# Pool-engine ordering of the set-up writes to the three key stacks, and the tensor engine's wait on them

A Trainium2 kernel in raw Bass, reviewed for correctness before it was run.

## The reference

~~~python
import numpy as np
import jax
import jax.numpy as jnp
def _softmax(x, axis=-1):
    return jax.nn.softmax(x, axis=axis)
def _gelu(x):
    return jax.nn.gelu(x, approximate=True)
def _silu(x):
    return jax.nn.silu(x)
def _sigmoid(x):
    return jax.nn.sigmoid(x)
def _layernorm(x, axis=-1, eps=1e-05):
    m = jnp.mean(x, axis=axis, keepdims=True)
    v = jnp.var(x, axis=axis, keepdims=True)
    return (x - m) / jnp.sqrt(v + eps)
def _scatter_add(tgt, idx, src, axis=0):
    return tgt.at[idx].add(src)
def _segment_sum(src, seg, n):
    return jax.ops.segment_sum(src, seg, n)
kernel_name = 'mk_early_fusion_d1_tok_img1024_r4_02ce2a'
def setup_inputs(seed: int=0):
    np.random.seed(seed)
    _w = jnp.asarray
    def _rec_inputs():
        import jax
        import jax.numpy as jnp
        _rk = jax.random.key(seed)
        x = 7.57192e-06 + 1.00007 * jax.random.normal(jax.random.fold_in(_rk, 1), (4, 3, 96, 96), jnp.float32)
        txt = 0.000741161 + 1.00074 * jax.random.normal(jax.random.fold_in(_rk, 2), (4, 512, 256), jnp.float32)
        return (x, txt)
    x, txt = _rec_inputs()
    def _L0_tok_setup():
        import jax, jax.numpy as jnp
        import numpy as np
        IMG = 224
        PATCH = 16
        C_IN = 3
        D = 256
        B = 64
        PATCH_DIM = C_IN * PATCH * PATCH
        key = jax.random.key(seed)
        k1, k2, k3 = jax.random.split(key, 3)
        x = jax.random.normal(k1, (B, C_IN, IMG, IMG), dtype=jnp.float32)
        W = jax.random.normal(k2, (D, PATCH_DIM), dtype=jnp.float32) * (1.0 / np.sqrt(PATCH_DIM))
        b = jax.random.normal(k3, (D,), dtype=jnp.float32) * 0.02
        return {'x': x, 'W': W, 'b': b}
    _L0_tok_all = _L0_tok_setup()
    _L0_tok_in = {k: v for k, v in _L0_tok_all.items() if k in ('W', 'b')}
    del _L0_tok_all
    def _L0_attn_setup():
        import jax, jax.numpy as jnp
        import numpy as np
        import math
        B, T, E = (1, 512, 256)
        H = 16
        D = E // H
        L = 64
        key = jax.random.key(seed)
        ks = jax.random.split(key, 7)
        s = lambda fan: 1.0 / math.sqrt(fan)
        return {'hidden_states': jax.random.normal(ks[0], (B, T, E), dtype=jnp.float32), 'Wq': jax.random.normal(ks[1], (E, E), dtype=jnp.float32) * s(E), 'Wk_down': jax.random.normal(ks[2], (L, E), dtype=jnp.float32) * s(E), 'Wv_down': jax.random.normal(ks[3], (L, E), dtype=jnp.float32) * s(E), 'q_to_latent': jax.random.normal(ks[4], (H, D, L), dtype=jnp.float32) * s(D), 'v_up': jax.random.normal(ks[5], (H, L, D), dtype=jnp.float32) * s(L), 'Wout': jax.random.normal(ks[6], (E, E), dtype=jnp.float32) * s(E)}
    _L0_attn_all = _L0_attn_setup()
    _L0_attn_in = {k: v for k, v in _L0_attn_all.items() if k in ('Wq', 'Wk_down', 'Wv_down', 'q_to_latent', 'v_up', 'Wout')}
    del _L0_attn_all
    def _L0_ffn_setup():
        import jax, jax.numpy as jnp
        import numpy as np
        import math
        EMBED_DIM = 256
        FFN_DIM = 1024
        N_EXPERTS = 8
        TOP_K = 2
        CAP_FACTOR = 1.25
        key = jax.random.key(seed)
        k0, k1, k2, k3 = jax.random.split(key, 4)
        B, S = (4, 512)
        x = jax.random.normal(k0, (B, S, EMBED_DIM), dtype=jnp.float32)
        Wr = jax.random.normal(k1, (EMBED_DIM, N_EXPERTS), dtype=jnp.float32) * 0.02
        W1 = jax.random.normal(k2, (N_EXPERTS, EMBED_DIM, FFN_DIM), dtype=jnp.float32) * 0.02
        W2 = jax.random.normal(k3, (N_EXPERTS, FFN_DIM, EMBED_DIM), dtype=jnp.float32) * 0.02
        return {'x': x, 'Wr': Wr, 'W1': W1, 'W2': W2}
    _L0_ffn_all = _L0_ffn_setup()
    _L0_ffn_in = {k: v for k, v in _L0_ffn_all.items() if k in ('Wr', 'W1', 'W2')}
    del _L0_ffn_all
    return {'x': x, 'txt': txt, 'L0_tok_W': _L0_tok_in['W'], 'L0_tok_b': _L0_tok_in['b'], 'L0_attn_Wq': _L0_attn_in['Wq'], 'L0_attn_Wk_down': _L0_attn_in['Wk_down'], 'L0_attn_Wv_down': _L0_attn_in['Wv_down'], 'L0_attn_q_to_latent': _L0_attn_in['q_to_latent'], 'L0_attn_v_up': _L0_attn_in['v_up'], 'L0_attn_Wout': _L0_attn_in['Wout'], 'L0_ffn_Wr': _L0_ffn_in['Wr'], 'L0_ffn_W1': _L0_ffn_in['W1'], 'L0_ffn_W2': _L0_ffn_in['W2']}
def reference(x, txt, L0_tok_W, L0_tok_b, L0_attn_Wq, L0_attn_Wk_down, L0_attn_Wv_down, L0_attn_q_to_latent, L0_attn_v_up, L0_attn_Wout, L0_ffn_Wr, L0_ffn_W1, L0_ffn_W2):
    import jax
    import jax.numpy as jnp
    def _L0_tok_ref(x, W, b):
        import jax, jax.numpy as jnp
        import numpy as np
        IMG = 224
        PATCH = 16
        C_IN = 3
        D = 256
        B = 64
        PATCH_DIM = C_IN * PATCH * PATCH
        Bx, C, H, Wd = x.shape
        p = PATCH
        Hp, Wp = (H // p, Wd // p)
        patches = x.reshape(Bx, C, Hp, p, Wp, p).transpose(0, 2, 3, 1, 4, 5)
        patches = patches.reshape(Bx, -1, PATCH_DIM)
        return jnp.einsum('bnp,dp->bnd', patches, W) + b
    def _L0_attn_ref(hidden_states, Wq, Wk_down, Wv_down, q_to_latent, v_up, Wout):
        import jax, jax.numpy as jnp
        import numpy as np
        import math
        B, T, E = (1, 512, 256)
        H = 16
        D = E // H
        L = 64
        b, t, e = hidden_states.shape
        h, d, l = q_to_latent.shape
        Q = (hidden_states @ Wq.T).reshape(b, t, h, d)
        latent_k = hidden_states @ Wk_down.T
        latent_v = hidden_states @ Wv_down.T
        q_lat = jnp.einsum('bthd,hdl->bthl', Q, q_to_latent)
        logits = jnp.einsum('bthl,bsl->bhts', q_lat, latent_k) / math.sqrt(l)
        causal = jnp.tril(jnp.ones((t, t), dtype=bool))
        logits = jnp.where(causal[None, None], logits, jnp.float32(-1e+30))
        attn = jax.nn.softmax(logits, axis=-1)
        ctx_lat = jnp.einsum('bhts,bsl->bhtl', attn, latent_v)
        heads = jnp.einsum('bhtl,hld->bthd', ctx_lat, v_up)
        out = heads.reshape(b, t, h * d) @ Wout.T
        return out
    def _L0_ffn_ref(x, Wr, W1, W2):
        import jax, jax.numpy as jnp
        import numpy as np
        import math
        EMBED_DIM = 256
        FFN_DIM = 1024
        N_EXPERTS = 8
        TOP_K = 2
        CAP_FACTOR = 1.25
        B, S, D = x.shape
        t = B * S
        xf = x.reshape(t, D)
        probs = jax.nn.softmax(xf.astype(jnp.float32) @ Wr, axis=-1)
        topk_probs, topk_experts = jax.lax.top_k(probs, TOP_K)
        cap = max(math.ceil(t * TOP_K * CAP_FACTOR / N_EXPERTS), 1)
        y = jnp.zeros_like(xf)
        for e in range(N_EXPERTS):
            mask = topk_experts == e
            gate = jnp.sum(jnp.where(mask, topk_probs, 0.0), axis=-1)
            has = jnp.any(mask, axis=-1)
            g_masked = jnp.where(has, gate, -jnp.inf)
            vals, idx = jax.lax.top_k(g_masked, cap)
            g = jnp.where(jnp.isfinite(vals), vals, 0.0)
            xe = xf[idx]
            h = jax.nn.relu(xe @ W1[e]) @ W2[e]
            y = y.at[idx].add(g[:, None] * h)
        return y.reshape(B, S, D)
    h = _L0_tok_ref(x, L0_tok_W, L0_tok_b)
    h = jnp.concatenate([h, txt], axis=1)
    h = h + _L0_attn_ref(_layernorm(h, axis=-1), L0_attn_Wq, L0_attn_Wk_down, L0_attn_Wv_down, L0_attn_q_to_latent, L0_attn_v_up, L0_attn_Wout)
    h = h + _L0_ffn_ref(_layernorm(h, axis=-1), L0_ffn_Wr, L0_ffn_W1, L0_ffn_W2)
    return h
_drawn_inputs = setup_inputs
def setup_inputs(seed=0):
    import zlib
    import numpy as np
    out = dict(_drawn_inputs(seed))
    spreads = {}
    factors = {'L0_tok_b': 6.291}
    for name, (base, spread) in spreads.items():
        noise = np.random.default_rng([zlib.crc32(name.encode()), seed]).standard_normal(out[name].shape)
        drawn = base * np.exp(spread * noise) if base else spread * noise
        out[name] = jnp.asarray(drawn.astype(out[name].dtype))
    for name, factor in factors.items():
        out[name] = (out[name] * factor).astype(out[name].dtype)
    return out
~~~

## The kernel before

This version failed with a data race:

~~~text
RaceCondition: Serialization hazard (Pool instruction with Q7 core 6 writing SBUF partitions 96-111 then Pool instruction with Q7 core 0 writing SBUF partitions 96-111): the earlier instruction is Pool instruction #23 and engine Pool is only synchronized with Pool instructions through #19 when the current instruction issues; two Q7 cores both reading, or both writing, the same 16 SBUF partitions at the same time can corrupt data and hang the Pool engine (seen on trn2 hardware). Make the Pool engine wait for the earlier instruction's completion before it issues the current one.
Earlier instruction:
I-496 :  PL Memset out=[dt.float32@Ks0_set+274:[[2560, 128], [320, 8], [1, 46]]] mode=Const constant=0 
Current instruction:
I-497 :  PL Memset out=[dt.uint32@Ks0_set+245760:[[2560, 32], [320, 8], [1, 274]]] mode=Const constant=1065369472  update:S[keys_const]++1
~~~

Parts that the change does not touch are left out, as marked.

~~~python
import concourse.bass as bass
from concourse import mybir
from contextlib import ExitStack
def early_fusion_kernel(nc, patchesT, txt, tokWT, tokb, WqT, WkvT, q2lT, vup, WoT, Wr, W1, W2, out):
    f32, bf16, u32 = mybir.dt.float32, mybir.dt.bfloat16, mybir.dt.uint32
    ALU = mybir.AluOpType
    ACT = mybir.ActivationFunctionType
    AX = mybir.AxisListType.X
    P = 128
    B, NTXT, D = txt.shape
    NIMG = patchesT.shape[1] // B
    T = NIMG + NTXT
    PK = patchesT.shape[0] // P
    DK = D // P
    HEADS, HD = 16, 16
    LAT = q2lT.shape[0]
    UH = P // HD
    UNITS = B * HEADS // UH
    HT = T // 2
    SP_ = 640
    NE, _, FF = W1.shape
    FK = FF // P
    NTOK = B * T
    TOPK = 2
    CAP = -(-NTOK * TOPK * 5 // (4 * NE))
    SLOTS = NE * CAP
    SROWS = -(-(SLOTS + 1) // P) * P
    EPS = 1e-5
    SCALE = float(LAT) ** -0.5
    NEG = -1e30
    QT = [(0, NIMG)] + [(NIMG + P * i, P) for i in range(NTXT // P)]
    NQ = len(QT)
    KT = [(P * i, min(P, T - P * i)) for i in range(-(-T // P))]
    NT = B * NQ
    QROWS = [0, 0, 0, 1, 1, 2]
    KROWS = [0, 1, 2, 0, 1, 0]
    CON = HD * len(QROWS)
    CONM = CON + 3
    SPIECE = [[(0, 0, 36, 0), (1, 0, 164, 36), (2, 0, 292, 200)],
              [(3, 0, 420, 0), (4, 512, 36, 420)],
              [(4, 0, 512, 0)]]
    TPIECE = [[(0, 0, 512, 0)],
              [(0, 512, 36, 0), (1, 128, 420, 36)],
              [(2, 256, 292, 0), (3, 384, 164, 292), (4, 512, 36, 456)]]
    TOFF = [0, 512, 968]
    PW = 1460
    DIAG = [(0, P), (512 + 36, P), (968, P), (968 + 292, P), (968 + 456, T - 4 * P)]
    SEG = []
    for pc, off in zip(TPIECE, TOFF):
        for kt, q0, w, c in pc:
            for h0 in (0, HT):
                lo, hi = max(q0, h0), min(q0 + w, h0 + HT)
                if lo < hi:
                    SEG.append((h0 // HT, kt, off + c + lo - q0, lo, hi - lo))
    SEG.sort()
    HTILE = [(i, min(P, HT - i)) for i in range(0, HT, P)]
    NP = 7
# ... lines 58 to 96 left out
    S_AT = {0: [0], 1: [1], 2: [2, 3], 3: [4, 5], 4: [6], 5: [7]}
# ... lines 98 to 129 left out
    ROUNDS = 30
# ... lines 131 to 136 left out
    with ctx:
        def sem(name):
            return ctx.enter_context(nc.semaphore(name))
        def sb(name, shape, dt, where=ctx):
            return where.enter_context(nc.sbuf_tensor(name, shape, dt))
        xs_d = nc.dram_tensor("split_scratch", [2, UNITS, 3, P, T], bf16).ap()
        xe_d = nc.dram_tensor("expert_in", [SROWS, 2 * D], bf16).ap()
        xhl_d = nc.dram_tensor("xhl_scratch", [P, NT, 2 * D], bf16).ap()
        y_d = nc.dram_tensor("expert_out", [SLOTS + 1, D], f32).ap()
        ident = sb("ident", [P, P], f32)
        identb = sb("identb", [P, P], bf16)
        H = sb("H", [P, B, NQ, D], f32)
        LG = sb("LG", [P, NT, NE], f32)
# ... lines 150 to 175 left out
        V = sb("V", [P, 2, NQ, HEADS, 1 + HD], f32, att)
        XS = sb("XS", [P, 2, 3, T], bf16, att)
        XR = sb("XR", [P, T], f32, att)
        Qs = [sb(f"Qs{i}", [P, UH, T], bf16, att) for i in range(3)]
        Ks = [sb(f"Ks{i}", [P, UH, SP_], bf16, att) for i in range(3)]
        mx = sb("mx", [P, 2, NQ + 1, UH], f32, att)
        NS = sb("NS", [UH, 3, T], bf16, att)
        NR = sb("NR", [UH, T], f32, att)
        Pr = sb("Pr", [P, NP, PW], f32, att)
        Of = sb("Of", [P, 2, 4, T], f32, att)
        RD = sb("RD", [P, 2, len(HTILE), 4], f32, att)
        first = sb("first", [P, 4], f32, att)
        emb = ExitStack()
        PT = sb("PT", [P, PK, B * NIMG], f32, emb)
        TW = sb("TW", [P, PK, D], f32, emb)
        tb = sb("tb", [1, D], f32, emb)
        emb.close()
        XHL = sb("XHL", [P, 2, NQ, 2 * D], bf16, att)
        xnT = sb("xnT", [P, 2, DK * P], f32, att)
        bankS = [ctx.enter_context(nc.psum_tensor(f"bankS{i}", [P, 512], f32)) for i in range(2)]
        bankT = [ctx.enter_context(nc.psum_tensor(f"bankT{i}", [P, 512], f32)) for i in range(2)]
        bankO = ctx.enter_context(nc.psum_tensor("bankO", [P, 2, 512], f32))
        bankM = [ctx.enter_context(nc.psum_tensor(f"bankM{i}", [P, 512], f32)) for i in range(2)]
# ... lines 199 to 201 left out
        pool_const, dve_const = sem("pool_const"), sem("dve_const")
        keys_const = sem("keys_const")
        m_full = [sem(f"m_full{i}") for i in range(2)]
        m_used = [sem(f"m_used{i}") for i in range(2)]
# ... lines 206 to 241 left out
            n = fills[key]
            eng.wait_ge(m_used[n % 2], n // 2 + 1)
        def open_fill(pe, key):
            n = fills[key]
            if n >= 2:
                pe.wait_ge(m_used[n % 2], n // 2)
            return bankM[n % 2]
        att.close()
        ffn = ExitStack()
        EP = sb("EP", [P, NT, NE], f32, ffn)
        E2 = sb("E2", [P, NT, NE], f32, ffn)
        E3 = sb("E3", [P, NT, NE], f32, ffn)
        OH = sb("OH", [P, TOPK, NT, NE], f32, ffn)
        G = sb("G", [P, NT, NE], f32, ffn)
        KEEP = sb("KEEP", [P, NT, NE], f32, ffn)
        POS = sb("POS", [P, NT, NE], f32, ffn)
        Xb = sb("Xb", [P, NT, NE], bf16, ffn)
        r20 = sb("r20", [P, 4, NT], f32, ffn)
        v8 = sb("v8", [P, NT, 8], f32, ffn)
        i8 = sb("i8", [P, NT, 8], u32, ffn)
        i8f = sb("i8f", [P, NT, 8], f32, ffn)
        thr = sb("thr", [P, NE], f32, ffn)
        cand = sb("cand", [P, NE], f32, ffn)
        c8 = sb("c8", [P, NE], f32, ffn)
        t8 = sb("t8", [P, NE], f32, ffn)
        room = sb("room", [P, NE], f32, ffn)
        route = ExitStack()
        XA = sb("XA", [P, NT, 2 * D], bf16, ffn)
        W1f = sb("W1f", [P, DK, FF], f32, ffn)
        W2f = sb("W2f", [P, FK, D], f32, ffn)
        W1s = sb("W1s", [P, 2, 2, DK, FF], bf16, ffn)
        W2s = sb("W2s", [P, 2, 2, FK, D], bf16, ffn)
        NST = -(-CAP // P)
        XE = sb("XE", [P, 2, NST, 2 * D], bf16, ffn)
        XT = sb("XT", [P, 2, 2 * DK, CAP], bf16, ffn)
        HH = sb("HH", [P, 2, FK, CAP], bf16, ffn)
        HL = sb("HL", [P, 2, FK, CAP], bf16, ffn)
        Y = sb("Y", [P, 2, NST, D], f32, ffn)
        ffn.close()
        comb = ExitStack()
        GY = sb("GY", [P, 4, TOPK, D], f32, comb)
        comb.close()
        ST = [(P * i, min(P, CAP - P * i)) for i in range(NST)]
        CH = [(0, (CAP + 1) // 2), ((CAP + 1) // 2, CAP // 2)]
        block = ctx.enter_context(nc.Block())
        @block.sync
        def _(sp):
            sp.dma_start(PT[:, :, :], patchesT.rearrange("(k p) n -> p k n", p=P)).then_inc(ld_tok, 16)
            sp.dma_start(TW[:, :, :], tokWT.rearrange("(k p) n -> p k n", p=P)).then_inc(ld_tok, 16)
            sp.dma_start(tb[:, :], tokb.unsqueeze(0)).then_inc(ld_tok, 16)
            for b in range(B):
                sp.dma_start(H[:, b, 1:, :], txt[b].rearrange("(i p) d -> p i d", p=P)).then_inc(ld_txt[b], 16)
                if b == 0:
                    sp.dma_start(wkv[:, :, :], WkvT.rearrange("(k p) n -> p k n", p=P)).then_inc(ld_att, 16)
                    sp.dma_start(wq[:, :, :], WqT.rearrange("(k p) n -> p k n", p=P)).then_inc(ld_att, 16)
                    sp.dma_start(q2l[:, :], q2lT).then_inc(ld_att, 16)
                    sp.dma_start(vu[LAT:2 * LAT, :], vup).then_inc(ld_att, 16)
                    sp.dma_start(wr[:, :, :], Wr.rearrange("(k p) n -> p k n", p=P)).then_inc(ld_att, 16)
                    sp.wait_ge(dve_const, 1)
                    wv = WoT.rearrange("(g j d) n -> j d g n", j=4, d=HD)
                    for j in range(4):
                        sp.dma_start(wo[32 * j + 1:32 * j + 1 + HD, :, :], wv[j]).then_inc(ld_att, 16)
            sp.dma_start(xe_d.rearrange("(p r) c -> p r c", p=P),
                         zero[:, :].unsqueeze(1).to_broadcast([P, SROWS // P, 2 * D])).then_inc(zeroed, 16)
            sp.dma_start(y_d[SLOTS:SLOTS + 1, :], zero[0:1, :].bitcast(f32)).then_inc(zeroed, 16)
            def split_out(which, u):
                sp.wait_ge(lo_ready, 2 * u + which + 1)
                sp.dma_start(xs_d[which, u].rearrange("s p t -> p s t"),
                             XS[:, which, :, :]).then_inc(split_stored[which], 16)
            def stack_in(which, u):
                stacks, rows = (Qs, QROWS) if which == 0 else (Ks, KROWS)
                sp.wait_ge(split_stored[which], 16 * (u + 1))
                if u >= 3:
                    n = 3 * UH * (u - 2) - 1
                    sp.wait_ge(t_full[n % 2], n // 2 + 1)
                for g, part in enumerate(rows):
                    sp.dma_start(stacks[u % 3][HD * g:HD * (g + 1), :, 0:T],
                                 xs_d[which, u, part].rearrange("(j d) t -> d j t", d=HD)
                                 ).then_inc(stack_ready[u % 3], 16)
            def max_rows(u):
                sp.wait_ge(nm_ready, u + 1)
                for g in range(3):
                    sp.dma_start(Qs[u % 3][CON + g:CON + g + 1, :, :],
                                 NS[:, g, :]).then_inc(maxrow_ready[u % 2], 16)
            for job in order:
                k, a = job[0], job[1]
                if k == "Qx":
                    split_out(0, a)
                elif k == "Kx":
                    split_out(1, a)
                elif k == "Qy":
                    stack_in(0, a)
                elif k == "Ky":
                    stack_in(1, a)
                elif k == "Mx":
                    max_rows(a)
                elif k == "RL" and job[2] == 0:
                    sp.wait_ge(xhl_ready, a + 1)
                    sp.dma_start(xhl_d[:, NQ * a:NQ * (a + 1), :], XHL[:, a % 2, :, :]).then_inc(xhl_stored, 16)
            sp.wait_ge(xhl_stored, 16 * B)
            used(sp, ("RL", B - 1, NQ - 1))
            sp.dma_start(XA[:, :, :], xhl_d).then_inc(xhl_loaded, 16)
            def load_weights(e):
                if e >= 1:
                    sp.wait_ge(whi_ready, e)
                    sp.wait_ge(wlo_ready, e)
                sp.dma_start(W1f[:, :, :], W1[e].rearrange("(k p) f -> p k f", p=P)).then_inc(w_loaded[e % 2], 16)
                sp.dma_start(W2f[:, :, :], W2[e].rearrange("(k p) d -> p k d", p=P)).then_inc(w_loaded[e % 2], 16)
            load_weights(0)
            sp.wait_ge(scattered, 16 * TOPK * NT)
            def load_slots(e):
                nfull = CAP // P
                if e >= 2:
                    n = NST * (e - 1) - 1
                    sp.wait_ge(tr_full[n % 2], n // 2 + 1)
                sp.dma_start(XE[:, e % 2, 0:nfull, :],
                             xe_d[e * CAP:e * CAP + nfull * P, :].rearrange("(i p) c -> p i c", p=P)
                             ).then_inc(xe_loaded[e % 2], 16)
                sp.dma_start(XE[0:CAP - nfull * P, e % 2, nfull, :],
                             xe_d[e * CAP + nfull * P:(e + 1) * CAP, :]).then_inc(xe_loaded[e % 2], 16)
            load_slots(0)
            load_weights(1)
            for e in range(NE):
                if e + 1 < NE:
                    load_slots(e + 1)
                if e + 2 < NE:
                    load_weights(e + 2)
                for i, (r0, n) in enumerate(ST):
                    q = e * NST + i
                    sp.wait_ge(y_used[q % 2], q // 2 + 1)
                    sp.dma_start(y_d[e * CAP + r0:e * CAP + r0 + n, :],
                                 Y[0:n, e % 2, i, :]).then_inc(y_stored[e % 2], 16)
            for t in range(NT):
                b, i = t // NQ, t % NQ
                sp.wait_ge(combined, t + 1)
                q0, n = QT[i]
                sp.dma_start(out[b, q0:q0 + n, :], H[0:n, b, i, :]).then_inc(stored, 16)
            sp.wait_ge(stored, 16 * NT)
        @block.gpsimd
        def _(pool):
            chain = [0]
            def link(ins):
                chain[0] += 1
                ins.then_inc(pool_chain, 1)
                pool.wait_ge(pool_chain, chain[0])
            link(nc.gpsimd.memset(ident[:, :], 0.0))
            link(nc.gpsimd.affine_select(out=ident[:, :], in_=ident[:, :], compare_op=ALU.not_equal, fill=1.0,
                                         base=0, pattern=[[-1, P]], channel_multiplier=1))
            nc.gpsimd.tensor_copy(identb[:, :], ident[:, :])
            link(nc.gpsimd.memset(maskn[:, :], 0.0))
            tri = maskn[:, T - P:T]
            link(nc.gpsimd.affine_select(out=tri, in_=tri, compare_op=ALU.is_ge, fill=NEG,
                                         base=0, pattern=[[-1, P]], channel_multiplier=1))
            link(nc.gpsimd.memset(first[:, :], 0.0))
            link(nc.gpsimd.affine_select(out=first[:, :], in_=first[:, :], compare_op=ALU.not_equal, fill=1.0,
                                         base=0, pattern=[[-32, 4]], channel_multiplier=1))
            link(nc.gpsimd.memset(trib[:, :], 1.0))
            link(nc.gpsimd.affine_select(out=trib[:, :], in_=trib[:, :], compare_op=ALU.is_gt, fill=0.0,
                                         base=0, pattern=[[1, P]], channel_multiplier=-1))
            link(nc.gpsimd.memset(valid[:, :, :], 1.0))
            for b in range(B):
                v = valid[:, b * NQ, :]
                link(nc.gpsimd.affine_select(out=v, in_=v, compare_op=ALU.is_gt, fill=0.0,
                                             base=NIMG, pattern=[[0, NE]], channel_multiplier=-1))
            nc.gpsimd.iota(iota8[:, :, :], pattern=[[0, NT], [1, NE]], base=0, channel_multiplier=0,
                           allow_small_or_imprecise_dtypes=True)
            nc.gpsimd.iota(base8[:, :, :], pattern=[[0, NT], [CAP, NE]], base=0, channel_multiplier=0,
                           allow_small_or_imprecise_dtypes=True)
            nc.gpsimd.memset(nhalf[:, :], -0.5).then_inc(pool_const, 1)
            for i in range(3):
                nc.gpsimd.memset(Ks[i][:, :, T:SP_].bitcast(f32), 0.0)
                nc.gpsimd.memset(Ks[i][CON:P, :, 0:T].bitcast(u32), 0x3F803F80).then_inc(keys_const, 1)
            norms = [0]
            def rstd():
                norms[0] += 1
                pool.wait_ge(mean_ready, norms[0])
                link(nc.gpsimd.tensor_scalar(ve[:, :], mv[:, :, 1], EPS, None, ALU.add))
                nc.gpsimd.tensor_tensor(rs[:, :], ve[:, :], nhalf[:, :], ALU.pow).then_inc(rstd_ready, 1)
            def causal(u, j, p):
                hh = UH * u + j
                n = 3 * hh + p
                pool.wait_ge(t_used[n % 2], n // 2 + 1)
                for c, w in ([DIAG[0]], [DIAG[1]], DIAG[2:])[p]:
                    v = Pr[:, hh % NP, c:c + w]
                    last = nc.gpsimd.affine_select(out=v, in_=v, compare_op=ALU.is_ge, fill=0.0,
                                                   base=0, pattern=[[1, w]], channel_multiplier=-1)
                if p == 2:
                    last.then_inc(prob_ready, 1)
            for job in order:
                k, a = job[0], job[1]
                if k == "rs":
                    rstd()
                elif k == "T":
                    causal(*job[1:])
                elif k == "hl":
                    pool.wait_ge(xhi_ready, a + 1)
                    nc.gpsimd.tensor_tensor(XHL[:, a % 2, :, D:2 * D], xh[:, :, :], XHL[:, a % 2, :, 0:D],
                                            ALU.subtract).then_inc(xhl_ready, 1)
            pool.wait_ge(idx_ready, 1)
            pool.wait_ge(zeroed, 32)
            pool.wait_ge(xhl_loaded, 16)
            for t in range(NT):
                n = QT[t % NQ][1]
                for c in range(TOPK):
                    nc.gpsimd.indirect_dma_start(
                        out=xe_d[:, :], out_offset=bass.IndirectOffsetOnAxis(ap=sidx[0:n, c, t:t + 1], axis=0),
                        in_=XA[0:n, t, :], in_offset=None, bounds_check=SLOTS - 1, oob_is_err=False,
                    ).then_inc(scattered, 16)
            for e in range(NE):
                pool.wait_ge(w_loaded[e % 2], 32 * (e // 2 + 1))
                pool.wait_ge(whi_ready, e + 1)
                if e >= 2:
                    q = (e - 1) * NST - 1
                    pool.wait_ge(y_full[q % 2], q // 2 + 1)
                nc.gpsimd.tensor_tensor(W1s[:, e % 2, 1, :, :], W1f[:, :, :], W1s[:, e % 2, 0, :, :], ALU.subtract)
                nc.gpsimd.tensor_tensor(W2s[:, e % 2, 1, :, :], W2f[:, :, :], W2s[:, e % 2, 0, :, :],
                                        ALU.subtract).then_inc(wlo_ready, 1)
            for p in range(2):
                n = sum(1 for e in range(NE) if e % 2 == p)
                pool.wait_ge(y_stored[p], 16 * NST * n)
            for t in range(NT):
                n = QT[t % NQ][1]
                if t >= 4:
                    pool.wait_ge(combined, t - 3)
                for c in range(TOPK):
                    nc.gpsimd.indirect_dma_start(
                        out=GY[0:n, t % 4, c, :], out_offset=None, in_=y_d[:, :],
                        in_offset=bass.IndirectOffsetOnAxis(ap=gidx[0:n, c, t:t + 1], axis=0),
                    ).then_inc(gathered[t % 4], 16)
        @block.tensor
        def _(pe):
            pe.wait_ge(dve_const, 1)
            def project(key, lhsT_of, rhs_of, nk, n=HT):
                bank = open_fill(pe, key)
                for k in range(nk):
                    last = nc.tensor.matmul(bank[:, 0:n], lhsT_of(k), rhs_of(k), start=(k == 0), stop=(k == nk - 1))
                last.then_inc(m_full[fills[key] % 2], 1)
            def embed(b):
                if b == 0:
                    pe.wait_ge(ld_tok, 48)
                bank = open_fill(pe, ("embed", b))
                o = bank[0:NIMG, 0:D]
                for k in range(PK):
                    nc.tensor.matmul(o, PT[:, k, NIMG * b:NIMG * (b + 1)], TW[:, k, :], start=(k == 0), stop=False)
                nc.tensor.matmul(o, ones[0:1, 0:NIMG], tb[0:1, :], start=False, stop=True
                                 ).then_inc(m_full[fills[("embed", b)] % 2], 1)
            def transpose_h(b, f):
                if b == 0 and f == 0:
                    pe.wait_ge(pool_const, 1)
                if f == 0:
                    pe.wait_ge(xhat_ready, ln_count[("ln1", b)])
                k, tiles = f // 2, (QT[0:3] if f % 2 == 0 else QT[3:5])
                bank = open_fill(pe, ("hT", b, f))
                for q0, n in tiles:
                    i = QT.index((q0, n))
                    c = q0 - tiles[0][0]
                    last = nc.tensor.transpose(bank[:, c:c + n], xh[0:n, i, P * k:P * (k + 1)], ident[0:n, 0:n])
                last.then_inc(m_full[fills[("hT", b, f)] % 2], 1)
            def kv(b, hf):
                if b == 0 and hf == 0:
                    pe.wait_ge(ld_att, 16 * 9)
                for f in range(4):
                    used(pe, ("hT", b, f))
                project(("kv", b, hf), lambda k: wkv[:, k, :], lambda k: hnT[:, k, HT * hf:HT * (hf + 1)], DK)
            def values(b, f):
                for hf in range(2):
                    used(pe, ("kv", b, hf))
                bank = open_fill(pe, ("V", b, f))
                for i in range(2 * f, min(2 * f + 2, len(KT))):
                    s0, n = KT[i]
                    last = nc.tensor.matmul(bank[0:n, D * (i % 2):D * (i % 2 + 1)], lat[LAT:2 * LAT, s0:s0 + n],
                                            vu[LAT:2 * LAT, :], start=True, stop=True)
                last.then_inc(m_full[fills[("V", b, f)] % 2], 1)
            def queries(u, hf):
                for f in range(4):
                    used(pe, ("hT", u // 2, f))
                m = P * (u % 2)
                project(("Q", u, hf), lambda k: wq[:, k, m:m + P], lambda k: hnT[:, k, HT * hf:HT * (hf + 1)], DK)
            def keys(u, hf):
                for h in range(2):
                    used(pe, ("kv", u // 2, h))
                m = P * (u % 2)
                project(("K", u, hf), lambda k: q2l[:, m:m + P], lambda k: lat[0:LAT, HT * hf:HT * (hf + 1)], 1)
            def scores(u, j, p):
                if j == 0 and p == 0:
                    pe.wait_ge(stack_ready[u % 3], 16 * 12 * (u // 3 + 1))
                    pe.wait_ge(keys_const, min(u, 2) + 1)
                n = 3 * (UH * u + j) + p
                if n >= 2:
                    pe.wait_ge(s_used[n % 2], n // 2)
                for i, s0, w, c in SPIECE[p]:
                    q0, nq = QT[i]
                    last = nc.tensor.matmul(bankS[n % 2][0:nq, c:c + w], Qs[u % 3][0:CON, j, q0:q0 + nq],
                                            Ks[u % 3][0:CON, j, s0:s0 + w], start=True, stop=True)
                last.then_inc(s_full[n % 2], 1)
            def transpose_max(u, f):
                pe.wait_ge(max_ready, u + 1)
                tiles = QT[0:3] if f == 0 else QT[3:5]
                bank = open_fill(pe, ("M", u, f))
                for q0, n in tiles:
                    i = QT.index((q0, n))
                    c = q0 - tiles[0][0]
                    last = nc.tensor.transpose(bank[0:UH, c:c + n], mx[0:n, u % 2, i, :], ident[0:n, 0:n])
                last.then_inc(m_full[fills[("M", u, f)] % 2], 1)
            def scores_t(u, j, p):
                if j == 0 and p == 0:
                    pe.wait_ge(maxrow_ready[u % 2], 48 * (u // 2 + 1))
                n = 3 * (UH * u + j) + p
                if n >= 2:
                    pe.wait_ge(t_used[n % 2], n // 2)
                for i, q0, w, c in TPIECE[p]:
                    last = nc.tensor.matmul(bankT[n % 2][:, c:c + w], Ks[u % 3][0:CONM, j, P * i:P * (i + 1)],
                                            Qs[u % 3][0:CONM, j, q0:q0 + w], start=True, stop=True)
                last.then_inc(t_full[n % 2], 1)
            def context(u, g, si):
                b, gi = u // 2, 2 * u + g
                if u == 0 and g == 0 and si == 0:
                    pe.wait_ge(dve_const, 2)
                if si == 0:
                    pe.wait_ge(prob_ready, 4 * (gi + 1))
                    used(pe, ("V", b, 2))
                    used(pe, ("V", b, 1))
                    if gi >= 1:
                        pe.wait_ge(o_used, gi)
                firsts = [SEG[0], next(s for s in SEG if s[0] == 1)]
                lasts = [[s for s in SEG if s[0] == h][-1] for h in range(2)]
                s = SEG[si]
                half, kt, c, q0, w = s
                n = KT[kt][1]
                for j in range(4):
                    hh = UH * u + 4 * g + j
                    last = nc.tensor.matmul(
                        bankO[32 * j:32 * j + 1 + HD, half, q0 - HT * half:q0 - HT * half + w],
                        V[0:n, b % 2, kt, (UH * (u % 2) + 4 * g + j), :],
                        Pr[0:n, hh % NP, c:c + w], start=(s in firsts), stop=(s in lasts),
                        tile_position=(0, 32 * j))
                if si == len(SEG) - 1:
                    last.then_inc(o_full, 1)
            def denominators(b, g):
                pe.wait_ge(o_used, 4 * b + g + 1)
                bank = open_fill(pe, ("N", b, g))
                d = bank[:, 0:2 * len(HTILE) * 4].rearrange("p (h i j) -> p h i j", h=2, j=4)
                for hf in range(2):
                    for i, (c0, w) in enumerate(HTILE):
                        c = HT * hf + c0
                        last = nc.tensor.matmul(d[0:w, hf, i, :], Of[:, b % 2, g, c:c + w], first[:, :],
                                                start=True, stop=True)
                last.then_inc(m_full[fills[("N", b, g)] % 2], 1)
            def reciprocals(b, g, hf):
                used(pe, ("N", b, g))
                bank = open_fill(pe, ("Nx", b, g, hf))
                for i, (c0, w) in enumerate(HTILE):
                    for j in range(4):
                        last = nc.tensor.matmul(bank[32 * j:32 * (j + 1), c0:c0 + w],
                                                RD[0:w, hf, i, j:j + 1].to_broadcast([w, 32]),
                                                ident[0:w, 0:w], start=True, stop=True, tile_position=(0, 32 * j))
                last.then_inc(m_full[fills[("Nx", b, g, hf)] % 2], 1)
            def attend_out(b, i):
                for hf in range(2):
                    used(pe, ("Nx", b, 3, hf))
                q0, n = QT[i]
                bank = open_fill(pe, ("W", b, i))
                for g in range(4):
                    last = nc.tensor.matmul(bank[0:n, 0:D], Of[:, b % 2, g, q0:q0 + n], wo[:, g, :],
                                            start=(g == 0), stop=(g == 3))
                last.then_inc(m_full[fills[("W", b, i)] % 2], 1)
            def router_t(b, i):
                pe.wait_ge(xhat_ready, ln_count[("ln2", b)])
                n = QT[i][1]
                bank = open_fill(pe, ("RT", b, i))
                for k in range(DK):
                    last = nc.tensor.transpose(bank[:, k * n:(k + 1) * n], xh[0:n, i, P * k:P * (k + 1)],
                                               ident[0:n, 0:n])
                last.then_inc(m_full[fills[("RT", b, i)] % 2], 1)
            def router(b, i):
                n = QT[i][1]
                used(pe, ("RT", b, i))
                bank = open_fill(pe, ("RL", b, i))
                for k in range(DK):
                    last = nc.tensor.matmul(bank[0:n, 0:NE], xnT[:, i % 2, k * n:(k + 1) * n],
                                            wr[:, k, :], start=(k == 0), stop=(k == DK - 1))
                last.then_inc(m_full[fills[("RL", b, i)] % 2], 1)
            stages = {"embed": embed, "hT": transpose_h, "kv": kv, "V": values, "Q": queries, "K": keys, "S": scores,
                      "M": transpose_max, "T": scores_t, "PV": context, "N": denominators, "Nx": reciprocals, "W": attend_out, "RT": router_t, "RL": router}
            for job in order:
                if job[0] in stages:
                    stages[job[0]](*job[1:])
            n_in = 0
            for r in range(ROUNDS):
                n_in += 1
                pe.wait_ge(cnt_in, n_in)
                bank = open_fill(pe, ("cnt", r))
                nc.tensor.matmul(bank[:, 0:NE], ones[:, :], c8[:, :], start=True, stop=True
                                 ).then_inc(m_full[fills[("cnt", r)] % 2], 1)
            n_in += 1
            pe.wait_ge(cnt_in, n_in)
            bank = open_fill(pe, ("cgt", 0))
            nc.tensor.matmul(bank[:, 0:NE], ones[:, :], c8[:, :], start=True, stop=True
                             ).then_inc(m_full[fills[("cgt", 0)] % 2], 1)
            for key in (("ceq", 0), ("pos", 0)):
                n_in += 1
                pe.wait_ge(cnt_in, n_in)
                bank = open_fill(pe, key)
                o = bank[:, 0:NT * NE].rearrange("p (t e) -> p t e", e=NE)
                nc.tensor.matmul(o, trib[:, :], Xb[:, :, :], start=True, stop=False)
                for t in range(NT - 1):
                    last = nc.tensor.matmul(o[:, t + 1:, :], onesb[:, :],
                                            Xb[:, t:t + 1, :].to_broadcast([P, NT - 1 - t, NE]),
                                            start=False, stop=(t == NT - 2))
                last.then_inc(m_full[fills[key] % 2], 1)
            trb = [bankT[i][:, 0:256].bitcast(bf16).rearrange("p (c s) -> p c s", c=4) for i in range(2)]
            hb = [bankS[0], bankS[1], bankO[:, 0, :], bankO[:, 1, :]]
            def slots_t(e, tiles):
                for i in tiles:
                    if i == 0:
                        pe.wait_ge(xe_loaded[e % 2], 32 * (e // 2 + 1))
                    n = ST[i][1]
                    q = e * NST + i
                    if q >= 2:
                        pe.wait_ge(tr_used[q % 2], q // 2)
                    for c in range(4):
                        last = nc.tensor.transpose(trb[q % 2][:, c, 0:n], XE[0:n, e % 2, i, P * c:P * (c + 1)],
                                                   identb[0:n, 0:n])
                    last.then_inc(tr_full[q % 2], 1)
            def up(e):
                pe.wait_ge(wlo_ready, e + 1)
                pe.wait_ge(whi_ready, e + 1)
                for i in (NST - 2, NST - 1):
                    q = e * NST + i
                    pe.wait_ge(tr_used[q % 2], q // 2 + 1)
                for ft in range(FK):
                    banks = []
                    for hf in range(2):
                        q = 2 * (e * FK + ft) + hf
                        if q >= 4:
                            pe.wait_ge(h_used[q % 4], q // 4)
                        banks.append(hb[q % 4])
                    terms = [(k, a, c) for k in range(DK) for a, c in ((0, 0), (0, 1), (1, 0))]
                    for ti, (k, a, c) in enumerate(terms):
                        for hf, (c0, w) in enumerate(CH):
                            last = nc.tensor.matmul(banks[hf][:, 0:w], W1s[:, e % 2, a, k, P * ft:P * (ft + 1)],
                                                    XT[:, e % 2, 2 * c + k, c0:c0 + w],
                                                    start=(ti == 0), stop=(ti == len(terms) - 1))
                            if ti == len(terms) - 1:
                                last.then_inc(h_full[(2 * (e * FK + ft) + hf) % 4], 1)
            def down(e):
                if e + 1 < NE:
                    slots_t(e + 1, (0, 1))
                for q in range(2 * (e + 1) * FK - 4, 2 * (e + 1) * FK - 2):
                    pe.wait_ge(h_used[q % 4], q // 4 + 1)
                for i, (r0, n) in enumerate(ST):
                    q = e * NST + i
                    if q >= 2:
                        pe.wait_ge(y_used[q % 2], q // 2)
                    for ft in range(FK):
                        if i == 0 and ft == FK - 1:
                            for h in range(2 * (e + 1) * FK - 2, 2 * (e + 1) * FK):
# ... lines 699 to 712 left out
        def _(act):
# ... lines 714 to 723 left out
            for job in order:
# ... lines 725 to 732 left out
                elif k == "V":
# ... lines 734 to 736 left out
                    filled(act, job)
                    for i in range(2 * f, min(2 * f + 2, len(KT))):
                        n = KT[i][1]
                        src = bankM[fills[job] % 2][0:n, D * (i % 2):D * (i % 2 + 1)]
# ... lines 741 to 800 left out
        def _(dve):
# ... lines 802 to 1031 left out
            for c in range(TOPK):
# ... lines 1033 to 1039 left out
                link(nc.vector.tensor_copy(sidx[:, c, :], r20[:, 3, :]))
                last = nc.vector.tensor_scalar(gidx[:, c, :], r20[:, 3, :], float(SLOTS), None, ALU.min)
                if c < TOPK - 1:
                    link(last)
# ... lines 1044 to 1095 left out
def kernel(**inputs):
# ... lines 1097 to 1118 left out
    args = [nc.dram_tensor(k, a.shape, mb.dt.from_np(a.dtype), kind="ExternalInput").ap() for k, a in arrays.items()]
    nb, nt, d = arrays["txt"].shape
    t = nt + arrays["patchesT"].shape[1] // nb
    o = nc.dram_tensor("out", (nb, t, d), mb.dt.float32, kind="ExternalOutput").ap()
# ... lines 1123 to 1126 left out
~~~

## The change

The three key stacks `Ks[0..2]` are prepared once on the Pool engine: zeros go into the padding columns `T:SP_`, and bf16 ones into rows 96 to 127, which multiply the max rows of the queries. The change makes the Pool engine wait for each of these memsets before it issues the next, because the second memset starts at partition 96 and so uses other Q7 cores for the same partitions. The tensor engine now waits on `keys_const` only for the first three units, when each stack is used for the first time.

~~~diff
--- before.py
+++ after.py
@@ -408,10 +408,11 @@
             nc.gpsimd.iota(base8[:, :, :], pattern=[[0, NT], [CAP, NE]], base=0, channel_multiplier=0,
                            allow_small_or_imprecise_dtypes=True)
             nc.gpsimd.memset(nhalf[:, :], -0.5).then_inc(pool_const, 1)
             for i in range(3):
-                nc.gpsimd.memset(Ks[i][:, :, T:SP_].bitcast(f32), 0.0)
+                link(nc.gpsimd.memset(Ks[i][:, :, T:SP_].bitcast(f32), 0.0))
                 nc.gpsimd.memset(Ks[i][CON:P, :, 0:T].bitcast(u32), 0x3F803F80).then_inc(keys_const, 1)
+                pool.wait_ge(keys_const, i + 1)
             norms = [0]
             def rstd():
                 norms[0] += 1
                 pool.wait_ge(mean_ready, norms[0])
@@ -524,9 +525,10 @@
                 project(("K", u, hf), lambda k: q2l[:, m:m + P], lambda k: lat[0:LAT, HT * hf:HT * (hf + 1)], 1)
             def scores(u, j, p):
                 if j == 0 and p == 0:
                     pe.wait_ge(stack_ready[u % 3], 16 * 12 * (u // 3 + 1))
-                    pe.wait_ge(keys_const, min(u, 2) + 1)
+                    if u < 3:
+                        pe.wait_ge(keys_const, u + 1)
                 n = 3 * (UH * u + j) + p
                 if n >= 2:
                     pe.wait_ge(s_used[n % 2], n // 2)
                 for i, s0, w, c in SPIECE[p]:
~~~

## The check

The check is the build for the chip, then a run in the instruction-level simulator with its race detector on. The run must end, and the outputs must be finite and agree with the reference within bounds. The ways it can end:

A. it passes
B. a data race: two accesses to the same memory (SBUF, PSUM or DRAM) that nothing orders, a PSUM bank conflict among them
C. a semaphore race: a wait that different increments can meet, or an increment or clear that is not ordered with a wait and can change what the wait sees
D. deadlock or hang: instructions wait on each other for ever, whether the build finds the cycle, the simulator stops, or the run times out
E. NaN or inf turns up in an output or on the way
F. wrong values: finite, but they differ from the reference by more than the check allows
G. a read of memory that was never written or still holds another tile's data, or an access out of bounds
H. the build refuses the kernel: no space, an operand or instruction that the hardware rules do not allow, or a check of the builder such as low-precision accumulation
I. the chip stops the program with an error

## The review, before the run

**Pool against Pool, the reported hazard.** The message shows that an instruction starting at partition 96 puts core 0 on partitions 96-111, where a full-height instruction uses core 6. The conflict is over partitions, so any unsynchronised full-height Pool instruction next to the memset of `Ks[i][CON:P, :, 0:T]` would count.
- Before it: `link(nc.gpsimd.memset(Ks[i][:, :, T:SP_].bitcast(f32), 0.0))` raises `pool_chain` and waits for the new count. That covers #23 and, in program order, the unlinked iotas and `nhalf` memset (#20 to #22).
- After it: `pool.wait_ge(keys_const, i + 1)` holds the next trip's full-height memset. On the last trip it holds the first `rstd()` instruction.
- Other compute instructions in the Pool block (`ident`, `identb`, `maskn`, `first`, `trib`, `valid`, `iota8`, `base8`, `nhalf`, `ve`, `rs`, `Pr`, `XHL`, `W1s`, `W2s`) start at partition 0 over all 128 partitions. The core mapping is the same for all of them, so no second pair of this kind exists. The Trainium skill's GPSIMD Engine Reference says that consecutive Pool instructions are no barrier between cores and asks for a completion wait, which is what was added.

**Counts.** `keys_const` gets one increment per trip, three in all, from Pool alone. Pool waits for 1, 2, 3. Tensor waits for `u + 1` with u = 0, 1, 2, so 1, 2, 3. For u >= 3 tensor has already seen 3, so the dropped wait was redundant. `pool_chain` moves only through `link`, and its counter follows the three added calls. Each new Pool wait needs only the instruction just issued, so no cycle can form.

**Coverage of `Ks`.** T = 36 + 512 = 548, SP_ = 640, CON = 96, CONM = 99.
- Columns 548 to 639 are zeroed on all rows.
- Rows 96 to 127 are ones in columns 0 to 547.
- Rows 0 to 95 come from six DMAs of 16 rows each into `0:T`.
- `scores_t` reads `Ks[u % 3][0:CONM, j, P * i:P * (i + 1)]`, up to column 639. Every byte is written, and the regions are disjoint. Reloads leave the ones and the padding alone.

**Memset value.** 0x3F803F80 has seven trailing zero bits and 23 significant bits, so even an fp32 immediate holds it exactly. The bitcasts cover even counts (92 and 548) at 4-byte offsets. The failing instruction already lowered with the expected patterns.

**Pool to later users.** The first `rstd` follows all three `keys_const` waits. Normalisation, projection and stacking then depend on `rstd_ready`, so the set-up is ordered before the stack DMAs as well as by the tensor wait.

**Reuse of stacks.** `stack_in` for u >= 3 waits on `n = 3 * UH * (u - 2) - 1`, which is the last `scores_t` of unit u - 3 (for u = 3, n = 23 and 12 increments of `t_full[1]`). Each unit adds 12 × 16 = 192 to `stack_ready[u % 3]`, matching `16 * 12 * (u // 3 + 1)`. The next user of a slot cannot add early.

**PSUM.** The eight banks are two each of S, T, O and M. The score pieces end at columns 492, 456 and 512; the transposed pieces at 512, 456 and 492. Each matmul in a piece has its own start and stop, so a cleared written-bit loses no sum.

**Numerics.** Padded keys give a score of 0 and exp 1, and `context` reads only `Pr[0:n]`, with n = 36 for the last key tile. The causal predicate `q - s >= 0` is right on each `DIAG` block.

**Least trust.** The earlier run stopped at Pool's 24th instruction, so it says nothing about what follows. The job order, the vector and scalar blocks, the reuse of `NS` and `XS`, and the FFN buffers laid over attention memory are hidden or only partly shown. A race or wrong value there is the main remaining risk; nothing visible points to one.

A 0.73, B 0.10, C 0.03, D 0.04, E 0.02, F 0.04, G 0.02, H 0.01, I 0.01

Forecast: A

## The result

The version passed the check.

## Why

**The two memsets of one trip.** The earlier run decides what was wrong. Both instructions in its message write `Ks0`, so both belong to trip i = 0.

Their bytes are disjoint: 46 words from word 274 of each 320-word row in one, words 0 to 273 of partitions 96-127 in the other. The complaint is about cores. A full-height memset puts core 6 on partitions 96-111, and a memset that starts at partition 96 puts core 0 there.

`link(nc.gpsimd.memset(Ks[i][:, :, T:SP_].bitcast(f32), 0.0))` now makes Pool wait for the first memset's completion before it issues the second.

In the message Pool was synchronised through #19. Between the last linked `affine_select` on `valid` and the padding memset stand exactly three unlinked instructions: two iotas and `nhalf`, so #20 to #22. They precede #23 in program order, and the wait on #23 settled them for the detector too, since the run passed.

**From one trip to the next.** The ones memset of trip i is followed by the full-height padding memset of trip i + 1, which is the same pair of cores in reverse order. `pool.wait_ge(keys_const, i + 1)` closes it. The semaphore rises by one per trip, so the waits for 1, 2 and 3 each need the increment just issued and cannot hang.

A wait for `i` would have lagged by one trip and held nothing. Linking only the padding memset would have left this second pair open. Neither was run.

**After the loop.** The wait also runs on trip 2. The next Pool compute is the `tensor_scalar` into `ve[:, :]` in `rstd()`, behind `pool.wait_ge(mean_ready, norms[0])`. No printed line ties `mean_ready` to the last ones memset, so the wait at the end of trip 2 is the visible ordering there. Placing the wait only between trips would have relied on timing or on lines outside the print (not run).

**The tensor engine.** `pe.wait_ge(keys_const, u + 1)` under `if u < 3` waits for 1, 2 and 3 on the first use of each stack. UNITS is 8, and the old form asked for 3 again in units 3 to 7. No printed line lowers `keys_const`, so those repeats held nothing.

`scores` reads only rows 0 to 95 and columns up to 547. It is `scores_t` that reads the ones rows and the padding, through `0:CONM` and columns up to 639. Its first wait in a unit, on `maxrow_ready`, comes after the maxima that `scores` feeds, as far as the names show; most of the vector block is not printed.

A guard of `u < 2` would have dropped the direct wait for `Ks[2]`. The Pool waits before `rstd` might still have ordered it indirectly (not run).

**Contents.** Rows 0 to 95 come from six DMAs of 16 rows into columns 0 to 547. Rows 96 to 127 are ones there, and columns 548 to 639 are zero on all rows. Later reloads touch neither constant region.

**What is not settled.** The pass covers the whole version. No run leaves out one of the two Pool waits or restores the old tensor wait, so their separate effects are inferred from the code and the one message. The earlier run stopped in the set-up, so everything after it rests on this single pass.

## On a chip

The message says this hazard was seen on trn2 hardware, and it asks for a wait on the earlier instruction's completion, which the new lines provide. The Trainium skill's GPSIMD Engine Reference asks for the same kind of wait where a Pool instruction reads partitions that another core wrote in the preceding one. No chip run is shown, so the timing of the eight Pool cores and the agreement of the values on hardware stay open. The skill's page "ScalarE: Activation LUTs" gives `exp` a measured error of up to 165 ULP on trn2 for inputs in [1, 2), and nothing printed shows whether the simulator reproduces it.

## The review in hindsight

The review was right. The deciding step was to read the message as a conflict over partitions and cores, not over bytes. It then looked for the same pair on both sides of the ones memset: the padding memset before it, the next trip's padding memset after it, and the first `rstd()` after the last trip. Each was closed by a quoted line, and the counts 1, 2, 3 were worked out for Pool and for the tensor engine.

It was also right to call the dropped tensor wait redundant, because in the printed code only Pool raises `keys_const`, nothing lowers it, and the tensor engine has already waited for 3.

One number needs a note, since it follows the message's numbering. The review says "The earlier run stopped at Pool's 24th instruction". Counted in the Pool block with B = 4, the padding memset of trip 0 is the 18th instruction written and the ones memset the 19th, while the message calls the former #23. The message's numbers therefore run five ahead of the block, for a reason nothing printed explains. The relative count used for #20 to #22 is sound, so the conclusion is unaffected.

## What to carry to other kernels

When a Pool instruction starts at a partition other than 0, work out which cores serve its partitions and compare them with the Pool instructions before and after it, even where the bytes are disjoint. Consecutive Pool instructions are no barrier between cores, so put a completion wait on both sides, across the loop's back edge and after its last trip. When a repeated wait is dropped, check that the semaphore only rises and that the same engine has already waited for its final value.
